# A change to a kernel

A Trainium2 kernel in Tile for eight cores. Each change is traced through the code before it is run; then its result is given, and at the end why.

## The inputs

From the reference program:

~~~python
kernel_name = 'mk_sandwich_d2_jaxref_r8_40702d'
~~~

The reference program's inputs, by name, type and shape, before any split over the cores:

~~~text
L0_attn_hidden_states: bfloat16 [2, 512, 256]
L0_attn_Wq: bfloat16 [256, 2048]
L0_attn_Wk: bfloat16 [256, 2048]
L0_attn_Wv: bfloat16 [256, 2048]
L0_attn_Wo: bfloat16 [2048, 256]
L0_attn_bo: bfloat16 [256]
L0_ffn_router_w: bfloat16 [256, 8]
L0_ffn_gate_w: bfloat16 [8, 256, 256]
L0_ffn_up_w: bfloat16 [8, 256, 256]
L0_ffn_down_w: bfloat16 [8, 256, 256]
L0_ffn_shared_gate_w: bfloat16 [256, 256]
L0_ffn_shared_up_w: bfloat16 [256, 256]
L0_ffn_shared_down_w: bfloat16 [256, 256]
L1_attn_Wqkv: bfloat16 [256, 384]
L1_attn_bqkv: bfloat16 [384]
L1_attn_Wo: bfloat16 [256, 256]
L1_attn_bo: bfloat16 [256]
L1_ffn_router_w: bfloat16 [256, 8]
L1_ffn_gate_w: bfloat16 [8, 256, 256]
L1_ffn_up_w: bfloat16 [8, 256, 256]
L1_ffn_down_w: bfloat16 [8, 256, 256]
L1_ffn_shared_gate_w: bfloat16 [256, 256]
L1_ffn_shared_up_w: bfloat16 [256, 256]
L1_ffn_shared_down_w: bfloat16 [256, 256]
~~~

## The kernel

This version passes the check below.

~~~python
from concourse import mybir
import concourse.bass as bass
from contextlib import ExitStack
F32 = mybir.dt.float32
BF = mybir.dt.bfloat16
FH = mybir.dt.float16
ALU = mybir.AluOpType
ACT = mybir.ActivationFunctionType
ET = mybir.EngineType
G = [list(range(8))]
EPS = 1e-5
KVS = 1.0 / 16.0
GU = (4, 6, 8, 10, 11, 12)
def input_shard_spec():
    hs = ("core_b", "hbm")
    return {
        "L0_attn_hidden_states": ("core_a", None, None),
        "L0_attn_Wk": (None, hs),
        "L0_attn_Wv": (None, hs),
    }
def kernel(tc, ins, outs):
    with tc.manual_schedule(engines={ET.PE, ET.Activation, ET.DVE, ET.Pool}):
        body(tc, ins, outs)
def body(tc, ins, outs):
    nc = tc.nc
    V, S, T, P, SY = nc.vector, nc.scalar, nc.tensor, nc.gpsimd, nc.sync
    with ExitStack() as ctx:
        cst = ctx.enter_context(tc.sbuf_pool(name="cst", bufs=1))
        hp_ = ctx.enter_context(tc.sbuf_pool(name="hp", bufs=3))
        def ct(name, shape, dt=FH):
            return cst.tile(shape, dt, name=name)
        pool = {}
        def pt_(name="pa"):
            return pool["p"].tile([128, 512], F32, name=name, tag="r", bufs=pool["n"])
        def keep(name):
            return pool["p"].tile([128, 512], F32, name=name, tag="k" + name, bufs=1)
        x = ins["L0_attn_hidden_states"]
        xb = ct("xb", [128, 4, 256], BF)
        xr = x[0].rearrange("(t p) d -> p t d", p=128)
        SY.dma_start(out=xb[:, 0:2], in_=xr[:, 0:2])
        wkv = ct("wkv", [128, 2, 1024], BF)
        S.dma_start(out=xb[:, 2:4], in_=xr[:, 2:4])
        SY.dma_start(out=wkv[:, :, 0:512], in_=ins["L0_attn_Wk"].rearrange("(k p) n -> p k n", p=128))
        S.dma_start(out=wkv[:, :, 512:1024], in_=ins["L0_attn_Wv"].rearrange("(k p) n -> p k n", p=128))
        wq = ct("wq", [128, 2, 2048], BF)
        SY.dma_start(out=wq[:], in_=ins["L0_attn_Wq"].rearrange("(k p) n -> p k n", p=128))
        wo = ct("wo", [128, 16, 256], BF)
        rwb = ct("rwb", [128, 4, 8], BF)
        for i, L in enumerate(("L0", "L1")):
            SY.dma_start(out=rwb[:, 2 * i:2 * i + 2], in_=ins[L + "_ffn_router_w"].rearrange("(k p) n -> p k n", p=128))
        wqkv = ct("wqkv", [128, 2, 384], BF)
        SY.dma_start(out=wqkv[:], in_=ins["L1_attn_Wqkv"].rearrange("(k p) n -> p k n", p=128))
        SY.dma_start(out=wo[:], in_=ins["L0_attn_Wo"].rearrange("(k p) n -> p k n", p=128))
        brow = ct("brow", [128, 896], BF)
        def load_ffn(L):
            w = {}
            gu = ct(L + "gu", [128, 9, 2, 2, 256], BF)
            dn = ct(L + "dn", [128, 9, 2, 256], BF)
            SY.dma_start(out=gu[:, 8, 0], in_=ins[L + "_ffn_shared_gate_w"].rearrange("(k p) n -> p k n", p=128))
            SY.dma_start(out=gu[:, 8, 1], in_=ins[L + "_ffn_shared_up_w"].rearrange("(k p) n -> p k n", p=128))
            SY.dma_start(out=dn[:, 8], in_=ins[L + "_ffn_shared_down_w"].rearrange("(k p) n -> p k n", p=128))
            for e in range(8):
                for q, nm in ((0, "gate"), (1, "up")):
                    SY.dma_start(out=gu[:, e, q], in_=ins[L + "_ffn_%s_w" % nm][e].rearrange("(k p) n -> p k n", p=128))
                SY.dma_start(out=dn[:, e], in_=ins[L + "_ffn_down_w"][e].rearrange("(k p) n -> p k n", p=128))
            w["gu"], w["dn"] = gu, dn
            return w
        zer = ct("zer", [128, 512], BF)
        V.memset(zer[:], 0.0)
        identf = ct("identf", [128, 128], F32)
        P.memset(identf[:], 0.0)
        P.affine_select(out=identf[:], in_=identf[:], compare_op=ALU.not_equal, fill=1.0, base=0,
                        pattern=[[-1, 128]], channel_multiplier=1)
        junk = ct("junk", [128, 8], F32)
        S.activation(out=junk[:], in_=zer[:, 0:8], func=ACT.Silu)
        mhalf = ct("mhalf", [128, 8], F32)
        V.memset(mhalf[:], -0.5)
        phalf = ct("phalf", [128, 1], F32)
        V.memset(phalf[:], 0.5)
        blk4 = ct("blk4", [128, 4], BF)
        V.memset(blk4[:], 0.0)
        for j in range(4):
            V.memset(blk4[32 * j:32 * j + 32, j:j + 1], 1.0)
        one4 = ct("one4", [4, 1], BF)
        V.memset(one4[:], 1.0)
        stt = ct("stt", [128, 13, 2, 6], F32)
        V.memset(stt[:, :, 1, :], 0.0)
        V.memset(stt[:, :, 1, 2:3], 256 * EPS)
        va = ct("va", [128, 4, 4, 2, 65])
        V.memset(va[:, :, :, :, 64:65], 1.0)
        pid_v = V.partition_id()
        ident = ct("ident", [128, 128])
        nident = ct("nident", [128, 128])
        V.tensor_scalar(out=nident[:], in0=identf[:], scalar1=-1.0, scalar2=None, op0=ALU.mult)
        V.tensor_copy(ident[:], identf[:])
        hident = ct("hident", [128, 128])
        P.memset(brow[:], 0.0)
        iota8 = ct("iota8", [128, 8], F32)
        P.iota(iota8[:], pattern=[[1, 8]], base=0, channel_multiplier=0, allow_small_or_imprecise_dtypes=True)
        stA = ExitStack()
        pool["p"] = stA.enter_context(tc.psum_pool(name="psA", bufs=1))
        pool["n"] = 5
        pool["w"] = "w"
        def warm(n, dep=None, cols=512):
            w = pool["p"].tile([128, 512], F32, name="warm", tag=pool["w"], bufs=pool["n"] if pool["w"] == "r" else 1)
            for i in range(n):
                T.matmul(out=w[0:128 if dep is None else dep.shape[1], 0:cols], lhsT=zer[:, 0:128] if dep is None else dep,
                         rhs=zer[:, 0:cols], start=True, stop=True)
        warm(8)
        si = [0]
        def ln_stats(src, nm, pw=True):
            i = si[0]
            si[0] += 1
            V.bn_stats(out=stt[:, i, 0, :], in_=src)
            mv = ct(nm + "mv", [128, 2], F32)
            V.bn_aggr(out=mv[:], in_=stt[:, i])
            rs = ct(nm + "rs", [128, 1], F32)
            P.tensor_tensor(out=rs[:], in0=mv[:, 1:2], in1=mhalf[:, 0:1], op=ALU.pow)
            return mv, rs
        def transp(dst, src_tiles, eng, nm, dt=FH, idn=None):
            pt = pt_("pt" + nm)
            pv = pt[:].bitcast(dt) if dt != F32 else pt[:]
            n = len(src_tiles)
            for i, s_ in enumerate(src_tiles):
                T.transpose(out=pv[:, i * 128:(i + 1) * 128], in_=s_, identity=(idn or ident)[:])
            if eng is S:
                S.copy(out=dst, in_=pv[:, 0:n * 128])
            else:
                V.tensor_copy(dst, pv[:, 0:n * 128])
        own = pid_v % 4
        b4 = (pid_v // 4) * 4
        mvA = ct("mvA", [128, 4, 2], F32)
        rsA = ct("rsA", [128, 4], F32)
        xn = ct("xn", [128, 4, 256])
        xT = ct("xT", [128, 4, 2, 128])
        def bn(t):
            V.bn_stats(out=stt[:, t, 0, :], in_=xb[:, t])
        def agg(t):
            V.bn_aggr(out=mvA[:, t], in_=stt[:, t])
            if t == 0:
                V.tensor_scalar(out=xn[:, t], in0=xb[:, t], scalar1=mvA[:, t, 0:1], scalar2=None, op0=ALU.subtract)
            else:
                S.activation(out=xn[:, t], in_=xb[:, t], func=ACT.Identity, scale=-1.0, bias=mvA[:, t, 0:1])
            if t % 2:
                P.tensor_tensor(out=rsA[:, t - 1:t + 1], in0=mvA[:, t - 1:t + 1, 1], in1=mhalf[:, 0:2], op=ALU.pow)
        si[0] = 4
        bn(0)
        agg(0)
        bn(1)
        bn(2)
        agg(1)
        bn(3)
        agg(2)
        agg(3)
        ka = ct("ka", [128, 4, 512])
        pkk = [keep("pkk0"), keep("pkk1")]
        pool["n"] = 5
        def trA(t):
            pt = pt_("ptA")
            for k in range(2):
                T.matmul(out=pt[:, k * 128:k * 128 + 128], lhsT=xn[:, t, k * 128:k * 128 + 128], rhs=(nident if t else ident)[:], start=True, stop=True)
            dst = xT[:, t].rearrange("p k n -> p (k n)")
            if t in (1, 2):
                V.tensor_copy(dst, pt[:, 0:256])
            else:
                S.copy(out=dst, in_=pt[:, 0:256])
        def kvproj(t):
            pk = pt_("pk")
            pvs = [pt_("pv")] if t < 3 else [pt_("pv"), pt_("pv")]
            n = 512 // len(pvs)
            for dk in range(2):
                T.matmul(out=pk[:], lhsT=xT[:, t, dk], rhs=wkv[:, dk, 0:512], start=dk == 0, stop=dk == 1)
            for i, p in enumerate(pvs):
                for dk in range(2):
                    T.matmul(out=p[:, 0:n], lhsT=xT[:, t, dk], rhs=wkv[:, dk, 512 + i * n:512 + (i + 1) * n], start=dk == 0, stop=dk == 1)
            S.activation(out=ka[:, t], in_=pk[:], func=ACT.Relu, scale=rsA[:, t:t + 1])
            for i, p in enumerate(pvs):
                dst = va[:, t, i * n // 128:(i + 1) * n // 128, :, 0:64]
                src = p[:, 0:n].rearrange("p (h a w) -> p h a w", a=2, w=64)
                if i:
                    S.activation(out=dst, in_=src, func=ACT.Copy, scale=rsA[:, t:t + 1])
                else:
                    V.tensor_scalar(out=dst, in0=src, scalar1=rsA[:, t:t + 1], scalar2=None, op0=ALU.mult)
        def kvmm(t):
            for h in range(4):
                T.matmul(out=pkk[h // 2][:, (h % 2) * 130:(h % 2) * 130 + 130], lhsT=ka[:, t, h * 128:(h + 1) * 128],
                         rhs=va[:, t, h].rearrange("p a w -> p (a w)"),
                         start=(t == 0 and h % 2 == 0), stop=t == 3, skip_group_check=True)
        SY.dma_start(out=brow[0:1, 0:256], in_=ins["L0_attn_bo"].rearrange("(o n) -> o n", o=1))
        SY.dma_start(out=brow[0:1, 256:640], in_=ins["L1_attn_bqkv"].rearrange("(o n) -> o n", o=1))
        SY.dma_start(out=brow[0:1, 640:896], in_=ins["L1_attn_bo"].rearrange("(o n) -> o n", o=1))
        e0 = ct("e0", [128, 128], BF)
        P.memset(e0[:], 0.0)
        P.memset(e0[0:1], 1.0)
        onesm = ct("onesm", [128, 128], F32)
        P.memset(onesm[:], 1.0 / 256)
        wqp = ct("wqp", [128, 2, 2, 4, 128], BF)
        wkp = ct("wkp", [128, 2, 2, 128], BF)
        bqp = ct("bqp", [128, 2, 4, 128], BF)
        bkp = ct("bkp", [128, 2, 128], BF)
        for t_ in (wqp, wkp, bqp, bkp):
            P.memset(t_[:], 0.0)
        rwf = {}
        rw0 = {}
        trA(0)
        trA(1)
        kvproj(0)
        trA(2)
        kvproj(1)
        trA(3)
        kvmm(0)
        kvproj(2)
        kvmm(1)
        kvproj(3)
        kvmm(2)
        xTo = ct("xTo", [128, 256])
        V.tensor_copy(xTo[:], xT[:, bass.ds(own, 1)].rearrange("p s k n -> p (s k n)"))
        kvmm(3)
        pay = ct("pay", [128, 4, 65])
        kvall = ct("kvall", [128, 8, 260])
        for b in range(2):
            for hh in range(2):
                src = pkk[b][64 * hh:64 * hh + 64, 0:260].rearrange("p (h w) -> p h w", w=130)[:, :, 65 * hh:65 * hh + 65]
                dst = pay[64 * hh:64 * hh + 64, 2 * b:2 * b + 2]
                if b == 0:
                    V.tensor_scalar(out=dst, in0=src, scalar1=KVS, scalar2=None, op0=ALU.mult)
                else:
                    S.mul(out=dst, in_=src, mul=KVS)
        with tc.collective(replica_groups=G, shared_outs=[kvall[:]], sems=1) as cc:
            inc = cc.remote_dma_broadcast_einops(kvall[:], pay[:].rearrange("p h w -> p (h w)"),
                                                 remote_sem=cc.sems[0], repeat="R p f -> S p R f")
            cc.wait_inc(cc.sems[0], inc, acquire=[kvall[:]])
        qT = ct("qT", [128, 16, 128])
        for i in range(4):
            pq = pt_("pq")
            for k in range(4):
                c = i * 4 + k
                for dk in range(2):
                    T.matmul(out=pq[:, k * 128:(k + 1) * 128], lhsT=wq[:, dk, c * 128:(c + 1) * 128],
                             rhs=xTo[:, dk * 128:dk * 128 + 128], start=dk == 0, stop=dk == 1)
            dst = qT[:, 4 * i:4 * i + 4].rearrange("p a b -> p (a b)")
            if i % 2:
                V.tensor_scalar(out=dst, in0=pq[:], scalar1=0.0, scalar2=None, op0=ALU.max)
            else:
                S.activation(out=dst, in_=pq[:], func=ACT.Relu)
        xo = ct("xo", [128, 256], BF)
        V.tensor_copy(xo[:], xb[:, bass.ds(own, 1)].rearrange("p s n -> p (s n)"))
        clipA = ct("clipA", [128, 1], F32)
        V.tensor_copy(clipA[:], mvA[:, bass.ds(own, 1), 1:2].rearrange("p s n -> p (s n)"))
        P.tensor_tensor(out=clipA[:], in0=clipA[:], in1=phalf[:], op=ALU.pow)
        P.tensor_scalar(out=clipA[:], in0=clipA[:], scalar1=1e-6 * KVS, scalar2=None, op0=ALU.mult)
        V.tensor_scalar(out=hident[:], in0=identf[:], scalar1=0.5, scalar2=None, op0=ALU.mult)
        for i, L in enumerate(("L0", "L1")):
            rw0[L] = ct(L + "rw0", [128, 2, 8], F32)
            V.tensor_copy(rw0[L][:], rwb[:, 2 * i:2 * i + 2])
        for dk in range(2):
            for v in range(2):
                P.tensor_copy(wqp[:, dk, v].rearrange("p r (j d) -> p r j d", d=32)[:, :, :, 0:8],
                              wqkv[:, dk, 0:256].rearrange("p (j v r d) -> p v r j d", v=2, r=4, d=8)[:, v])
                P.tensor_copy(wkp[:, dk, v].rearrange("p (j d) -> p j d", d=32)[:, :, 0:8],
                              wqkv[:, dk, 256:320].rearrange("p (j v d) -> p v j d", v=2, d=8)[:, v])
        for v in range(2):
            P.tensor_copy(bqp[0:1, v].rearrange("p r (j d) -> p r j d", d=32)[:, :, :, 0:8],
                          brow[0:1, 256:512].rearrange("p (j v r d) -> p v r j d", v=2, r=4, d=8)[:, v])
            P.tensor_copy(bkp[0:1, v].rearrange("p (j d) -> p j d", d=32)[:, :, 0:8],
                          brow[0:1, 512:576].rearrange("p (j v d) -> p v j d", v=2, d=8)[:, v])
        W0 = load_ffn("L0")
        wo1 = ct("wo1", [128, 2, 256], BF)
        SY.dma_start(out=wo1[:], in_=ins["L1_attn_Wo"].rearrange("(k p) n -> p k n", p=128))
        W1 = load_ffn("L1")
        warm(3)
        kvs = ct("kvs", [128, 16, 65])
        V.tensor_copy(kvs[:].rearrange("p h w -> p (h w)"), kvall[:, bass.ds(b4, 4)].rearrange("p s f -> p (s f)"))
        pn = [pt_("pn0"), pt_("pn1")]
        for c in range(16):
            for hh in range(2):
                sl = slice(64 * hh, 64 * hh + 64)
                T.matmul(out=pn[hh][:, c:c + 1], lhsT=qT[sl, c], rhs=kvs[sl, c, 64:65], start=True, stop=True)
        nrm = ct("nrm", [128, 2, 16], F32)
        for hh in range(2):
            V.tensor_scalar(out=nrm[:, hh], in0=pn[hh][:, 0:16], scalar1=clipA[:], scalar2=None, op0=ALU.max)
        V.reciprocal(nrm[:], nrm[:])
        on = ct("on", [128, 16, 2, 64])
        oT = ct("oT", [128, 16, 128])
        pool["n"] = 5
        pos = {}
        for q2 in range(2):
            pos[q2] = [pt_("po"), pt_("po")]
            for i in range(8):
                c = q2 * 8 + i
                for hh in range(2):
                    sl = slice(64 * hh, 64 * hh + 64)
                    T.matmul(out=pos[q2][hh][:, i * 64:(i + 1) * 64], lhsT=qT[sl, c], rhs=kvs[sl, c, 0:64], start=True, stop=True)
            for hh in range(2):
                if q2 == 1 and hh == 1:
                    for i in range(8):
                        S.activation(out=on[:, 8 + i, 1], in_=pos[1][1][:, i * 64:(i + 1) * 64], func=ACT.Copy, scale=nrm[:, 1, 8 + i:9 + i])
                    continue
                V.tensor_tensor(out=on[:, q2 * 8:q2 * 8 + 8, hh],
                                in0=pos[q2][hh][:].rearrange("p (h w) -> p h w", w=64),
                                in1=nrm[:, hh, q2 * 8:q2 * 8 + 8].unsqueeze(2).to_broadcast([128, 8, 64]), op=ALU.mult)
        warm(3)
        pr = pt_("pr")
        for i, L in enumerate(("L0", "L1")):
            for dk in range(2):
                T.matmul(out=pr[:, 8 * i:8 * i + 8], lhsT=onesm[:], rhs=rw0[L][:, dk], start=dk == 0, stop=dk == 1)
        pw = keep("pkk0")
        T.matmul(out=pw[:, 0:256], lhsT=e0[:], rhs=brow[:, 0:256], start=True, stop=False)
        for c8 in range(2):
            for h_ in range(2):
                pt = pt_("ptO")
                pv = pt[:, 0:256].bitcast(FH)
                for i in range(4):
                    T.transpose(out=pv[:, i * 128:(i + 1) * 128], in_=on[:, c8 * 8 + h_ * 4 + i].rearrange("p a b -> p (a b)"), identity=ident[:])
                dst = oT[:, c8 * 8 + h_ * 4:c8 * 8 + h_ * 4 + 4].rearrange("p a b -> p (a b)")
                if c8 == h_:
                    V.tensor_copy(dst, pv)
                else:
                    S.copy(out=dst, in_=pv)
        for c in range(16):
            T.matmul(out=pw[:, 0:256], lhsT=oT[:, c], rhs=wo[:, c], start=False, stop=c == 15)
        for i, L in enumerate(("L0", "L1")):
            rwf[L] = ct(L + "rwf", [128, 2, 8], F32)
            V.tensor_tensor(out=rwf[L][:], in0=rw0[L][:], in1=pr[:, 8 * i:8 * i + 8].unsqueeze(1).to_broadcast([128, 2, 8]),
                            op=ALU.subtract)
        bq8 = ct("bq8", [128, 2, 4], F32)
        bk2 = ct("bk2", [128, 2], F32)
        bv = ct("bv", [128, 64], F32)
        def gut(q):
            return pool["p"].tile([128, 512], F32, name="gu%d" % q, tag="gu%d" % q, bufs=3 - q)
        def bias_mm():
            pbq = gut(0)
            for v in range(2):
                for r in range(4):
                    T.matmul(out=pbq[:, v * 4 + r:v * 4 + r + 1], lhsT=bqp[:, v, r], rhs=e0[:, 0:1], start=True, stop=True)
                T.matmul(out=pbq[:, 8 + v:9 + v], lhsT=bkp[:, v], rhs=e0[:, 0:1], start=True, stop=True)
            T.matmul(out=pbq[:, 16:80], lhsT=e0[:], rhs=brow[:, 576:640], start=True, stop=True)
            return pbq
        def bias_copy(pbq):
            V.tensor_copy(bq8[:].rearrange("p v r -> p (v r)"), pbq[:, 0:8])
            V.tensor_copy(bk2[:], pbq[:, 8:10])
            V.tensor_copy(bv[:], pbq[:, 16:80])
        def residual(pw_ap, xprev, nm):
            mv, rs = ln_stats(pw_ap, nm)
            xa = ct(nm + "xa", [128, 256], F32)
            V.scalar_tensor_tensor(out=xa[:], in0=pw_ap, scalar=rs[:], in1=xprev, op0=ALU.mult, op1=ALU.add)
            xnew = ct(nm + "x", [128, 256], F32)
            def exact():
                nm_ = ct(nm + "nm", [128, 1], F32)
                P.tensor_tensor(out=nm_[:], in0=mv[:, 0:1], in1=rs[:], op=ALU.mult)
                P.tensor_scalar(out=xnew[:], in0=xa[:], scalar1=nm_[:], scalar2=None, op0=ALU.subtract)
            return xa, xnew, exact
        def moe(xin, exact, W, L, last=False):
            py = keep("py")
            xTf = ct(L + "xTf", [128, 2, 128], F32)
            transp(xTf[:].rearrange("p k n -> p (k n)"), [xin[:, 0:128], xin[:, 128:256]], S, L + "f", F32, identf)
            pl = pt_("pl")
            for dk in range(2):
                T.matmul(out=pl[:, 0:8], lhsT=xTf[:, dk], rhs=rwf[L][:, dk], start=dk == 0, stop=dk == 1)
            mv, rs = ln_stats(xin[:], L + "m")
            exact()
            xnh = ct(L + "xnh", [128, 256])
            V.tensor_scalar(out=xnh[:], in0=xin[:], scalar1=mv[:, 0:1], scalar2=None, op0=ALU.subtract)
            if L == "L0":
                pbq = bias_mm()
                warm(1)
            else:
                warm(2)
            hrs = ct(L + "hrs", [128, 1], F32)
            V.tensor_scalar(out=hrs[:], in0=rs[:], scalar1=0.5, scalar2=None, op0=ALU.mult)
            th8 = ct(L + "th8", [128, 8], F32)
            S.activation(out=th8[:], in_=pl[:, 0:8], func=ACT.Tanh, scale=hrs[:])
            m8 = ct(L + "m8", [128, 8], F32)
            dr = ct(L + "dr", [128, 128])
            V.tensor_scalar(out=dr[:], in0=ident[:], scalar1=rs[:], scalar2=None, op0=ALU.mult)
            pxb = gut(1)
            for dk in range(2):
                T.matmul(out=pxb[:, dk * 128:dk * 128 + 128], lhsT=xnh[:, dk * 128:dk * 128 + 128], rhs=dr[:], start=True, stop=True)
            xTb = ct(L + "xTb", [128, 2, 128])
            S.copy(out=xTb[:].rearrange("p k n -> p (k n)"), in_=pxb[:, 0:256])
            th = ct(L + "th", [128, 8], F32)
            V.max(out=th[:], in_=th8[:])
            dsc = ct(L + "dsc", [128, 128])
            V.scalar_tensor_tensor(out=dsc[:], in0=dr[:], scalar=th[:, 0:1], in1=dr[:], op0=ALU.mult, op1=ALU.add)
            V.max(out=m8[:], in_=pl[:, 0:8])
            pxs = gut(1)
            for dk in range(2):
                T.matmul(out=pxs[:, dk * 128:dk * 128 + 128], lhsT=xnh[:, dk * 128:dk * 128 + 128], rhs=dsc[:], start=True, stop=True)
            xsT = ct(L + "xsT", [128, 2, 128])
            ix = ct(L + "ix", [128, 8], mybir.dt.uint32)
            V.max_index(out=ix[:], in_max=m8[:], in_values=pl[:, 0:8])
            V.tensor_copy(xsT[:].rearrange("p k n -> p (k n)"), pxs[:, 0:256])
            ixf = ct(L + "ixf", [128, 1], F32)
            V.tensor_copy(ixf[:], ix[:, 0:1])
            mask = ct(L + "mask", [128, 8])
            V.tensor_scalar(out=mask[:], in0=iota8[:], scalar1=ixf[:], scalar2=None, op0=ALU.is_equal)
            M = ct(L + "M", [128, 8, 128])
            first = [True]
            pg = {}
            def gu(e, q):
                xt = xTb if e == 8 else xsT
                pg[e, q] = gut(q)
                for f in range(2):
                    for dk in range(2):
                        T.matmul(out=pg[e, q][:, f * 128:f * 128 + 128],
                                 lhsT=W["gu"][:, e, q, dk, f * 128:f * 128 + 128],
                                 rhs=xt[:, dk], start=dk == 0, stop=dk == 1)
            def silu(e):
                sg = hp_.tile([128, 2, 128], FH, name="sg", tag="sg")
                S.activation(out=sg[:].rearrange("p f t -> p (f t)"), in_=pg[e, 0][:, 0:256], func=ACT.Silu, scale=1.0 if e == 8 else 0.5)
                return sg
            def msk(e, sg):
                sm = hp_.tile([128, 2, 128], FH, name="sm", tag="sm")
                V.tensor_tensor(out=sm[:], in0=sg[:], in1=M[:, e].unsqueeze(1).to_broadcast([128, 2, 128]), op=ALU.mult)
                return sm
            def hid(e, sm):
                h = hp_.tile([128, 2, 128], FH, name="h", tag="h")
                if e == 7:
                    for f in range(2):
                        V.tensor_tensor(out=h[:, f], in0=pg[e, 1][:, f * 128:f * 128 + 128], in1=sm[:, f], op=ALU.mult)
                else:
                    V.tensor_tensor(out=h[:].rearrange("p f t -> p (f t)"), in0=pg[e, 1][:, 0:256],
                                    in1=sm[:].rearrange("p f t -> p (f t)"), op=ALU.mult)
                return h
            def down(e, hm):
                for f in range(2):
                    T.matmul(out=py[:, 0:256], lhsT=hm[:, f], rhs=W["dn"][:, e, f], start=first[0], stop=(e == 7 and f == 1))
                    first[0] = False
            def masks(i):
                pm = pt_("pm")
                for e in range(4):
                    T.matmul(out=pm[:, e * 128:e * 128 + 128], lhsT=mask[:, i * 4 + e:i * 4 + e + 1].to_broadcast([128, 128]),
                             rhs=hident[:], start=True, stop=True)
                return pm
            def mcopy(i, pm):
                S.copy(out=M[:, i * 4:i * 4 + 4].rearrange("p e t -> p (e t)"), in_=pm[:])
            gu(8, 0)
            gu(8, 1)
            if L == "L0":
                bias_copy(pbq)
            gu(0, 0)
            gu(0, 1)
            sg8 = silu(8)
            pm0 = masks(0)
            hm8 = hid(8, sg8)
            mcopy(0, pm0)
            gu(1, 0)
            gu(1, 1)
            sg = silu(0)
            sm = {0: msk(0, sg)}
            down(8, hm8)
            gu(2, 0)
            sg = silu(1)
            pm1 = masks(1)
            mcopy(1, pm1)
            hm = hid(0, sm[0])
            sm[1] = msk(1, sg)
            sg = silu(2)
            for e in range(8):
                if e < 6:
                    gu(e + 2, 1)
                if e < 5:
                    gu(e + 3, 0)
                hn = hid(e + 1, sm[e + 1]) if e < 7 else None
                if e < 6:
                    sm[e + 2] = msk(e + 2, sg)
                if e < 5:
                    sg = silu(e + 3)
                down(e, hm)
                hm = hn
            if not last:
                S.activation(out=junk[:], in_=sg[:, 0, 0:8], func=ACT.Exp)
                warm(12)
            return py[:, 0:256]
        x1a, x1, ex1 = residual(pw[:, 0:256], xo[:], "r0")
        warm(6)
        stA.close()
        stM = ExitStack()
        pool["p"] = stM.enter_context(tc.psum_pool(name="psM", bufs=1))
        pool["n"] = 2
        pool["w"] = "r"
        pyo = moe(x1a, ex1, W0, "L0")
        x2a, x2, ex2 = residual(pyo, x1[:], "r1")
        mv, rs = ln_stats(x2a[:], "c")
        ex2()
        stM.close()
        stC = ExitStack()
        psC = stC.enter_context(tc.psum_pool(name="psC", bufs=1))
        pool["w"] = "w"
        pool["p"] = psC
        def psc2(name):
            return psC.tile([128, 1024], F32, name=name, tag="psc", bufs=3)
        xc = ct("xc", [128, 256])
        V.tensor_scalar(out=xc[:], in0=x2a[:], scalar1=mv[:, 0:1], scalar2=None, op0=ALU.subtract)
        drc = ct("drc", [128, 128])
        V.tensor_scalar(out=drc[:], in0=ident[:], scalar1=rs[:], scalar2=None, op0=ALU.mult)
        xcT = ct("xcT", [128, 2, 128])
        pxc = psc2("pxc")
        for dk in range(2):
            T.matmul(out=pxc[:, dk * 128:dk * 128 + 128], lhsT=xc[:, dk * 128:dk * 128 + 128], rhs=drc[:], start=True, stop=True)
        V.tensor_copy(xcT[:].rearrange("p k n -> p (k n)"), pxc[:, 0:256])
        kvp = ct("kvp", [128, 320])
        qc = ct("qc", [128, 2, 4, 128])
        def qproj(v, tiles):
            for r2 in range(2):
                for r in range(2):
                    for dk in range(2):
                        T.matmul(out=tiles[r2][:, r * 128:r * 128 + 128], lhsT=wqp[:, dk, v, 2 * r2 + r], rhs=xcT[:, dk],
                                 start=dk == 0, stop=dk == 1)
                V.tensor_tensor(out=qc[:, v, 2 * r2:2 * r2 + 2], in0=tiles[r2].rearrange("p (r t) -> p r t", r=2),
                                in1=bq8[:, v, 2 * r2:2 * r2 + 2].unsqueeze(2).to_broadcast([128, 2, 128]), op=ALU.add)
        pk2 = psc2("pk2")
        pk3 = psc2("pk3")
        def qtiles():
            return [psC.tile([128, 512], F32, name="qt" + t, tag=t, bufs=1)[:, 0:256] for t in ("av", "w")]
        qproj(0, qtiles())
        for v in range(2):
            for dk in range(2):
                T.matmul(out=(pk3 if v else pk2)[:, 0:128], lhsT=wkp[:, dk, v], rhs=xcT[:, dk], start=dk == 0, stop=dk == 1)
            S.activation(out=kvp[:, v * 128:v * 128 + 128], in_=(pk3 if v else pk2)[:, 0:128], func=ACT.Identity, bias=bk2[:, v:v + 1])
        for dk in range(2):
            T.matmul(out=pk2[:, 512:576], lhsT=xcT[:, dk], rhs=wqkv[:, dk, 320:384], start=dk == 0, stop=dk == 1)
        V.tensor_tensor(out=kvp[:, 256:320], in0=pk2[:, 512:576], in1=bv[:], op=ALU.add)
        kva = ct("kva", [128, 8, 320])
        with tc.collective(replica_groups=G, shared_outs=[kva[:]], sems=1) as cc:
            inc = cc.remote_dma_broadcast_einops(kva[:], kvp[:], remote_sem=cc.sems[0], repeat="R p f -> S p R f")
            cc.wait_inc(cc.sems[0], inc, acquire=[kva[:]])
        v9 = ct("v9", [128, 4, 8, 9])
        kc = ct("kc", [128, 4, 2, 128])
        SCL = 1.0 / (8.0 ** 0.5)
        units = [(kt, v, jp) for kt in range(4) for v in range(2) for jp in range(2)]
        def scores(u):
            kt, v, jp = units[u]
            psc = psC.tile([128, 1024], F32, name="psc", tag="psc", bufs=3)
            for i in range(2):
                j = jp * 2 + i
                kk = kvp[32 * j:32 * j + 8, v * 128:v * 128 + 128] if kt == 0 else kc[32 * j:32 * j + 8, kt, v]
                T.matmul(out=psc[:, i * 512:i * 512 + 512], lhsT=kk,
                         rhs=qc[32 * j:32 * j + 8, v].rearrange("p r t -> p (r t)"), start=True, stop=True)
            return psc
        def av_mm(unit, pe, first=False):
            kt, v, jp = unit
            for i in range(2):
                g = (jp * 2 + i) * 2 + v
                for r in range(4):
                    h = 4 * g + r
                    T.matmul(out=av[:, h * 9:h * 9 + 9], lhsT=pe[:, i, r * 128:r * 128 + 128], rhs=v9[:, kt, g],
                             start=first and i == 0 and r == 0, stop=kt == 3, skip_group_check=True)
        sqq = ct("sqq", [128, 2, 512], BF)
        sqk = ct("sqk", [128, 1024], BF)
        mx = ct("mx", [4, 4], F32)
        sf = ct("sf", [4, 1], BF)
        fl = ct("fl", [1, 1], mybir.dt.int32)
        def norm2(i, src):
            pn2 = psC.tile([128, 512], F32, name="pn2", tag="w", bufs=1)
            T.matmul(out=pn2[0:4, :], lhsT=blk4[:], rhs=src, start=True, stop=True)
            V.tensor_reduce(out=mx[:, i:i + 1], in_=pn2[0:4, :], axis=mybir.AxisListType.X, op=ALU.max)
        def guard(step):
            if step == 0:
                for v in range(2):
                    f = qc[:, v].rearrange("p r t -> p (r t)")
                    V.tensor_tensor(out=sqq[:, v], in0=f, in1=f, op=ALU.mult)
                V.tensor_tensor(out=sqk[:, 0:256], in0=kvp[:, 0:256], in1=kvp[:, 0:256], op=ALU.mult)
                f = kc[:, 1:4].rearrange("p k v t -> p (k v t)")
                V.tensor_tensor(out=sqk[:, 256:1024], in0=f, in1=f, op=ALU.mult)
            elif step <= 2:
                norm2(step - 1, sqq[:, step - 1])
            elif step <= 4:
                norm2(step - 1, sqk[:, (step - 3) * 512:(step - 2) * 512])
            elif step == 5:
                m2 = ct("m2", [4, 2], F32)
                for i in range(2):
                    V.tensor_reduce(out=m2[:, i:i + 1], in_=mx[:, 2 * i:2 * i + 2], axis=mybir.AxisListType.X, op=ALU.max)
                mp = ct("mp", [4, 1], F32)
                V.tensor_tensor(out=mp[:], in0=m2[:, 0:1], in1=m2[:, 1:2], op=ALU.mult)
                V.tensor_scalar(out=sf[:], in0=mp[:], scalar1=60.0 * 60.0 * 8.0, scalar2=None, op0=ALU.is_le)
                pf = psC.tile([128, 512], F32, name="pf", tag="w", bufs=1)
                T.matmul(out=pf[0:1, 0:1], lhsT=sf[:], rhs=one4[:], start=True, stop=True)
                V.tensor_scalar(out=fl[:], in0=pf[0:1, 0:1], scalar1=3.5, scalar2=None, op0=ALU.is_lt)
        def shifted():
            m32 = ct("m32", [128, 32], F32)
            def kk(kt, j, v):
                return kvp[32 * j:32 * j + 8, v * 128:v * 128 + 128] if kt == 0 else kc[32 * j:32 * j + 8, kt, v]
            for h in range(32):
                g, r = h // 4, h % 4
                j, v = g // 2, g % 2
                psm = psC.tile([128, 1024], F32, name="psm", tag="psc", bufs=3)
                for kt in range(4):
                    T.matmul(out=psm[:, kt * 128:kt * 128 + 128], lhsT=qc[32 * j:32 * j + 8, v, r], rhs=kk(kt, j, v),
                             start=True, stop=True)
                V.tensor_reduce(out=m32[:, h:h + 1], in_=psm[:, 0:512], axis=mybir.AxisListType.X, op=ALU.max)
            mh = ct("mh", [128, 32], BF)
            ml = ct("ml", [128, 32], F32)
            V.tensor_copy(mh[:], m32[:])
            V.tensor_tensor(out=ml[:], in0=m32[:], in1=mh[:], op=ALU.subtract)
            mhf = ct("mhf", [128, 32], F32)
            V.tensor_copy(mhf[:], mh[:])
            nones = ct("nones", [128, 128], BF)
            V.memset(nones[:], -1.0)
            dg = ct("dg", [128, 2, 8, 128], BF)
            for v in range(2):
                for jp in range(2):
                    for i in range(2):
                        for r in range(4):
                            h = 4 * ((jp * 2 + i) * 2 + v) + r
                            for p, src in enumerate((mhf, ml)):
                                V.tensor_scalar(out=dg[:, p, i * 4 + r], in0=identf[:], scalar1=src[:, h:h + 1], scalar2=None, op0=ALU.mult)
                    for kt in range(4):
                        psc = psC.tile([128, 1024], F32, name="psc", tag="psc", bufs=3)
                        for i in range(2):
                            j = jp * 2 + i
                            o = psc[:, i * 512:i * 512 + 512]
                            T.matmul(out=o, lhsT=kk(kt, j, v), rhs=qc[32 * j:32 * j + 8, v].rearrange("p r t -> p (r t)"),
                                     start=True, stop=False)
                            for p in range(2):
                                T.matmul(out=o, lhsT=nones[:], rhs=dg[:, p, i * 4:i * 4 + 4].rearrange("p r t -> p (r t)"),
                                         start=False, stop=p == 1)
                        pe = hp_.tile([128, 2, 512], BF, name="pe", tag="pe")
                        S.activation(out=pe[:].rearrange("p a b -> p (a b)"), in_=psc[:], func=ACT.Exp, scale=SCL)
                        av_mm((kt, v, jp), pe, first=(v == 0 and jp == 0 and kt == 0))
            S.activation(out=junk[:], in_=zer[:, 0:8], func=ACT.Silu)
        pend = [scores(0), scores(1)]
        qproj(1, qtiles())
        V.memset(v9[:, :, :, 8:9], 1.0)
        V.tensor_copy(v9[:, 0, :, 0:8], kvp[:, 256:320].rearrange("p (g d) -> p g d", d=8))
        for i in range(1, 4):
            sl = bass.ds(b4 + (own + i) % 4, 1)
            V.tensor_copy(kc[:, i].rearrange("p v t -> p (v t)"), kva[:, sl, 0:256].rearrange("p s f -> p (s f)"))
            V.tensor_copy(v9[:, i, :, 0:8], kva[:, sl, 256:320].rearrange("p s (g d) -> p (s g) d", d=8))
        pend.append(scores(2))
        av = psC.tile([128, 512], F32, name="av", tag="av", bufs=1)
        for u in range(16):
            psc = pend.pop(0)
            pe = hp_.tile([128, 2, 512], BF, name="pe", tag="pe")
            S.activation(out=pe[:].rearrange("p a b -> p (a b)"), in_=psc[:], func=ACT.Exp, scale=SCL)
            if u + 3 < 16:
                pend.append(scores(u + 3))
            if u in GU:
                guard(GU.index(u))
            if u in (12, 13):
                warm(2)
            if u == 14:
                warm(1)
            av_mm(units[u], pe, first=u == 0)
        S.activation(out=junk[:], in_=pe[:, 0, 0:8], func=ACT.Silu)
        idx = {ET.PE: T.value_load(fl[:], min_val=0, max_val=1), ET.Activation: S.value_load(fl[:], min_val=0, max_val=1),
               ET.DVE: V.value_load(fl[:], min_val=0, max_val=1)}
        for arm in tc.Switch(idx, 2):
            if arm:
                shifted()
        warm(2)
        stC.close()
        stD = ctx.enter_context(ExitStack())
        rd = ct("rd", [128, 32], F32)
        a3 = av[:, 0:288].rearrange("p (h w) -> p h w", w=9)
        V.reciprocal(rd[:], a3[:, :, 8])
        oc = ct("oc", [128, 32, 8])
        V.tensor_tensor(out=oc[:], in0=a3[:, :, 0:8], in1=rd[:].unsqueeze(2).to_broadcast([128, 32, 8]), op=ALU.mult)
        pool["p"] = stD.enter_context(tc.psum_pool(name="psD", bufs=1))
        pool["w"] = "r"
        ocT = ct("ocT", [128, 2, 128])
        ocf = oc[:].rearrange("p h d -> p (h d)")
        pw2 = pt_("pw2")
        T.matmul(out=pw2[:, 0:256], lhsT=e0[:], rhs=brow[:, 640:896], start=True, stop=False)
        transp(ocT[:].rearrange("p k n -> p (k n)"), [ocf[:, 0:128], ocf[:, 128:256]], V, "oc")
        for k in range(2):
            T.matmul(out=pw2[:, 0:256], lhsT=ocT[:, k], rhs=wo1[:, k], start=False, stop=k == 1)
        x3a, x3, ex3 = residual(pw2[:, 0:256], x2[:], "r2")
        warm(4)
        pyo = moe(x3a, ex3, W1, "L1", last=True)
        mv, rs = ln_stats(pyo, "fin")
        y = ct("finy", [128, 256], F32)
        V.tensor_scalar(out=y[:], in0=pyo, scalar1=mv[:, 0:1], scalar2=None, op0=ALU.subtract)
        fin = ct("fin", [128, 256], BF)
        V.scalar_tensor_tensor(out=fin[:], in0=y[:], scalar=rs[:], in1=x3[:], op0=ALU.mult, op1=ALU.add)
        fall = ct("fall", [128, 8, 256], BF)
        ov = outs[0][:].rearrange("b (t p) d -> p (b t) d", p=128)
        with tc.collective(replica_groups=G, shared_outs=[fall[:]], sems=4) as cc:
            for i in range(4):
                sl = slice(32 * i, 32 * i + 32)
                inc = cc.remote_dma_broadcast_einops(fall[sl], fin[sl], remote_sem=cc.sems[i], repeat="R p f -> S p R f")
            for i, q in enumerate((SY, S, SY, S)):
                sl = slice(32 * i, 32 * i + 32)
                cc.wait_inc(cc.sems[i], inc, acquire=[fall[sl]])
                q.dma_start(out=ov[sl], in_=fall[sl])
~~~

## The check

Each version is built for the chip and then run in the instruction-level simulator with its race detector on. The run must end, and the outputs must be finite and agree with the reference within bounds. A version can fail by a data race, a semaphore race, a deadlock, NaN or inf, wrong values, a read of memory that it has not written, or a refusal by the build. The simulator fills memory that was never written with NaN and refuses most reads of bytes that still belong to an earlier tile. Tile gives a tile its slot at its first write; tiles of one tag take their slots in the order in which the code first writes them, while other ready work may be reordered; a deadlock over slots is found when the kernel is built.

## Change 1, to the kernel above

~~~diff
--- before.py
+++ after.py
@@ -10,7 +10,6 @@
 G = [list(range(8))]
 EPS = 1e-5
 KVS = 1.0 / 16.0
-GU = (4, 6, 8, 10, 11, 12)
 def input_shard_spec():
     hs = ("core_b", "hbm")
     return {
@@ -81,8 +80,8 @@
         V.memset(blk4[:], 0.0)
         for j in range(4):
             V.memset(blk4[32 * j:32 * j + 32, j:j + 1], 1.0)
-        one4 = ct("one4", [4, 1], BF)
-        V.memset(one4[:], 1.0)
+        one1 = ct("one1", [128, 1], BF)
+        V.memset(one1[:], 1.0)
         stt = ct("stt", [128, 13, 2, 6], F32)
         V.memset(stt[:, :, 1, :], 0.0)
         V.memset(stt[:, :, 1, 2:3], 256 * EPS)
@@ -350,51 +349,51 @@
                 P.tensor_tensor(out=nm_[:], in0=mv[:, 0:1], in1=rs[:], op=ALU.mult)
                 P.tensor_scalar(out=xnew[:], in0=xa[:], scalar1=nm_[:], scalar2=None, op0=ALU.subtract)
             return xa, xnew, exact
-        def moe(xin, exact, W, L, last=False):
-            py = keep("py")
-            xTf = ct(L + "xTf", [128, 2, 128], F32)
+        def moe(xin, exact, W, L, last=False, a="", py=None):
+            py = keep("py") if py is None else py
+            xTf = ct(a + L + "xTf", [128, 2, 128], F32)
             transp(xTf[:].rearrange("p k n -> p (k n)"), [xin[:, 0:128], xin[:, 128:256]], S, L + "f", F32, identf)
             pl = pt_("pl")
             for dk in range(2):
                 T.matmul(out=pl[:, 0:8], lhsT=xTf[:, dk], rhs=rwf[L][:, dk], start=dk == 0, stop=dk == 1)
-            mv, rs = ln_stats(xin[:], L + "m")
+            mv, rs = ln_stats(xin[:], a + L + "m")
             exact()
-            xnh = ct(L + "xnh", [128, 256])
+            xnh = ct(a + L + "xnh", [128, 256])
             V.tensor_scalar(out=xnh[:], in0=xin[:], scalar1=mv[:, 0:1], scalar2=None, op0=ALU.subtract)
             if L == "L0":
                 pbq = bias_mm()
                 warm(1)
             else:
                 warm(2)
-            hrs = ct(L + "hrs", [128, 1], F32)
+            hrs = ct(a + L + "hrs", [128, 1], F32)
             V.tensor_scalar(out=hrs[:], in0=rs[:], scalar1=0.5, scalar2=None, op0=ALU.mult)
-            th8 = ct(L + "th8", [128, 8], F32)
+            th8 = ct(a + L + "th8", [128, 8], F32)
             S.activation(out=th8[:], in_=pl[:, 0:8], func=ACT.Tanh, scale=hrs[:])
-            m8 = ct(L + "m8", [128, 8], F32)
-            dr = ct(L + "dr", [128, 128])
+            m8 = ct(a + L + "m8", [128, 8], F32)
+            dr = ct(a + L + "dr", [128, 128])
             V.tensor_scalar(out=dr[:], in0=ident[:], scalar1=rs[:], scalar2=None, op0=ALU.mult)
             pxb = gut(1)
             for dk in range(2):
                 T.matmul(out=pxb[:, dk * 128:dk * 128 + 128], lhsT=xnh[:, dk * 128:dk * 128 + 128], rhs=dr[:], start=True, stop=True)
-            xTb = ct(L + "xTb", [128, 2, 128])
+            xTb = ct(a + L + "xTb", [128, 2, 128])
             S.copy(out=xTb[:].rearrange("p k n -> p (k n)"), in_=pxb[:, 0:256])
-            th = ct(L + "th", [128, 8], F32)
+            th = ct(a + L + "th", [128, 8], F32)
             V.max(out=th[:], in_=th8[:])
-            dsc = ct(L + "dsc", [128, 128])
+            dsc = ct(a + L + "dsc", [128, 128])
             V.scalar_tensor_tensor(out=dsc[:], in0=dr[:], scalar=th[:, 0:1], in1=dr[:], op0=ALU.mult, op1=ALU.add)
             V.max(out=m8[:], in_=pl[:, 0:8])
             pxs = gut(1)
             for dk in range(2):
                 T.matmul(out=pxs[:, dk * 128:dk * 128 + 128], lhsT=xnh[:, dk * 128:dk * 128 + 128], rhs=dsc[:], start=True, stop=True)
-            xsT = ct(L + "xsT", [128, 2, 128])
-            ix = ct(L + "ix", [128, 8], mybir.dt.uint32)
+            xsT = ct(a + L + "xsT", [128, 2, 128])
+            ix = ct(a + L + "ix", [128, 8], mybir.dt.uint32)
             V.max_index(out=ix[:], in_max=m8[:], in_values=pl[:, 0:8])
             V.tensor_copy(xsT[:].rearrange("p k n -> p (k n)"), pxs[:, 0:256])
-            ixf = ct(L + "ixf", [128, 1], F32)
+            ixf = ct(a + L + "ixf", [128, 1], F32)
             V.tensor_copy(ixf[:], ix[:, 0:1])
-            mask = ct(L + "mask", [128, 8])
+            mask = ct(a + L + "mask", [128, 8])
             V.tensor_scalar(out=mask[:], in0=iota8[:], scalar1=ixf[:], scalar2=None, op0=ALU.is_equal)
-            M = ct(L + "M", [128, 8, 128])
+            M = ct(a + L + "M", [128, 8, 128])
             first = [True]
             pg = {}
             def gu(e, q):
@@ -485,6 +484,7 @@
         ex2()
         stM.close()
         stC = ExitStack()
+        psV = ctx.enter_context(tc.psum_pool(name="psV", bufs=1))
         psC = stC.enter_context(tc.psum_pool(name="psC", bufs=1))
         pool["w"] = "w"
         pool["p"] = psC
@@ -512,7 +512,7 @@
         pk2 = psc2("pk2")
         pk3 = psc2("pk3")
         def qtiles():
-            return [psC.tile([128, 512], F32, name="qt" + t, tag=t, bufs=1)[:, 0:256] for t in ("av", "w")]
+            return [p.tile([128, 512], F32, name="qt" + t, tag=t, bufs=1)[:, 0:256] for p, t in ((psV, "av"), (psC, "w"))]
         qproj(0, qtiles())
         for v in range(2):
             for dk in range(2):
@@ -546,37 +546,25 @@
                     h = 4 * g + r
                     T.matmul(out=av[:, h * 9:h * 9 + 9], lhsT=pe[:, i, r * 128:r * 128 + 128], rhs=v9[:, kt, g],
                              start=first and i == 0 and r == 0, stop=kt == 3, skip_group_check=True)
-        sqq = ct("sqq", [128, 2, 512], BF)
-        sqk = ct("sqk", [128, 1024], BF)
-        mx = ct("mx", [4, 4], F32)
-        sf = ct("sf", [4, 1], BF)
         fl = ct("fl", [1, 1], mybir.dt.int32)
-        def norm2(i, src):
-            pn2 = psC.tile([128, 512], F32, name="pn2", tag="w", bufs=1)
-            T.matmul(out=pn2[0:4, :], lhsT=blk4[:], rhs=src, start=True, stop=True)
-            V.tensor_reduce(out=mx[:, i:i + 1], in_=pn2[0:4, :], axis=mybir.AxisListType.X, op=ALU.max)
+        AX = mybir.AxisListType
+        mq = ct("mq", [128, 2], F32)
+        mk = ct("mk", [128, 2, 2], F32)
+        pr8 = ct("pr8", [128, 2, 4], BF)
         def guard(step):
             if step == 0:
-                for v in range(2):
-                    f = qc[:, v].rearrange("p r t -> p (r t)")
-                    V.tensor_tensor(out=sqq[:, v], in0=f, in1=f, op=ALU.mult)
-                V.tensor_tensor(out=sqk[:, 0:256], in0=kvp[:, 0:256], in1=kvp[:, 0:256], op=ALU.mult)
-                f = kc[:, 1:4].rearrange("p k v t -> p (k v t)")
-                V.tensor_tensor(out=sqk[:, 256:1024], in0=f, in1=f, op=ALU.mult)
-            elif step <= 2:
-                norm2(step - 1, sqq[:, step - 1])
-            elif step <= 4:
-                norm2(step - 1, sqk[:, (step - 3) * 512:(step - 2) * 512])
-            elif step == 5:
-                m2 = ct("m2", [4, 2], F32)
-                for i in range(2):
-                    V.tensor_reduce(out=m2[:, i:i + 1], in_=mx[:, 2 * i:2 * i + 2], axis=mybir.AxisListType.X, op=ALU.max)
-                mp = ct("mp", [4, 1], F32)
-                V.tensor_tensor(out=mp[:], in0=m2[:, 0:1], in1=m2[:, 1:2], op=ALU.mult)
-                V.tensor_scalar(out=sf[:], in0=mp[:], scalar1=60.0 * 60.0 * 8.0, scalar2=None, op0=ALU.is_le)
+                V.tensor_reduce(out=mq[:], in_=qc[:].rearrange("p v r t -> p v (r t)"), axis=AX.X, op=ALU.max, apply_absolute_value=True)
+                V.tensor_reduce(out=mk[:, 0], in_=kvp[:, 0:256].rearrange("p (v t) -> p v t", v=2), axis=AX.X, op=ALU.max, apply_absolute_value=True)
+                V.tensor_reduce(out=mk[:, 1], in_=kc[:, 1:4].rearrange("p k v t -> p v k t"), axis=AX.XY, op=ALU.max, apply_absolute_value=True)
+                V.tensor_tensor(out=mk[:, 0], in0=mk[:, 0], in1=mk[:, 1], op=ALU.max)
+                V.tensor_tensor(out=mq[:], in0=mq[:], in1=mk[:, 0], op=ALU.mult)
+                V.tensor_tensor(out=pr8[:], in0=mq[:].unsqueeze(2).to_broadcast([128, 2, 4]), in1=blk4[:].unsqueeze(1).to_broadcast([128, 2, 4]), op=ALU.mult)
+            else:
                 pf = psC.tile([128, 512], F32, name="pf", tag="w", bufs=1)
-                T.matmul(out=pf[0:1, 0:1], lhsT=sf[:], rhs=one4[:], start=True, stop=True)
-                V.tensor_scalar(out=fl[:], in0=pf[0:1, 0:1], scalar1=3.5, scalar2=None, op0=ALU.is_lt)
+                T.matmul(out=pf[0:1, 0:8], lhsT=one1[:], rhs=pr8[:].rearrange("p v j -> p (v j)"), start=True, stop=True)
+                pmx = ct("pmx", [1, 1], F32)
+                V.tensor_reduce(out=pmx[:], in_=pf[0:1, 0:8], axis=AX.X, op=ALU.max)
+                V.tensor_scalar(out=fl[:], in0=pmx[:], scalar1=60.0 * 8.0 ** 0.5, scalar2=None, op0=ALU.is_gt)
         def shifted():
             m32 = ct("m32", [128, 32], F32)
             def kk(kt, j, v):
@@ -584,7 +572,7 @@
             for h in range(32):
                 g, r = h // 4, h % 4
                 j, v = g // 2, g % 2
-                psm = psC.tile([128, 1024], F32, name="psm", tag="psc", bufs=3)
+                psm = pt_("psm")
                 for kt in range(4):
                     T.matmul(out=psm[:, kt * 128:kt * 128 + 128], lhsT=qc[32 * j:32 * j + 8, v, r], rhs=kk(kt, j, v),
                              start=True, stop=True)
@@ -606,17 +594,16 @@
                             for p, src in enumerate((mhf, ml)):
                                 V.tensor_scalar(out=dg[:, p, i * 4 + r], in0=identf[:], scalar1=src[:, h:h + 1], scalar2=None, op0=ALU.mult)
                     for kt in range(4):
-                        psc = psC.tile([128, 1024], F32, name="psc", tag="psc", bufs=3)
+                        pe = hp_.tile([128, 2, 512], BF, name="pe", tag="pe")
                         for i in range(2):
                             j = jp * 2 + i
-                            o = psc[:, i * 512:i * 512 + 512]
+                            o = pt_("psh")[:]
                             T.matmul(out=o, lhsT=kk(kt, j, v), rhs=qc[32 * j:32 * j + 8, v].rearrange("p r t -> p (r t)"),
                                      start=True, stop=False)
                             for p in range(2):
                                 T.matmul(out=o, lhsT=nones[:], rhs=dg[:, p, i * 4:i * 4 + 4].rearrange("p r t -> p (r t)"),
                                          start=False, stop=p == 1)
-                        pe = hp_.tile([128, 2, 512], BF, name="pe", tag="pe")
-                        S.activation(out=pe[:].rearrange("p a b -> p (a b)"), in_=psc[:], func=ACT.Exp, scale=SCL)
+                            S.activation(out=pe[:, i], in_=o, func=ACT.Exp, scale=SCL)
                         av_mm((kt, v, jp), pe, first=(v == 0 and jp == 0 and kt == 0))
             S.activation(out=junk[:], in_=zer[:, 0:8], func=ACT.Silu)
         pend = [scores(0), scores(1)]
@@ -628,51 +615,56 @@
             V.tensor_copy(kc[:, i].rearrange("p v t -> p (v t)"), kva[:, sl, 0:256].rearrange("p s f -> p (s f)"))
             V.tensor_copy(v9[:, i, :, 0:8], kva[:, sl, 256:320].rearrange("p s (g d) -> p (s g) d", d=8))
         pend.append(scores(2))
-        av = psC.tile([128, 512], F32, name="av", tag="av", bufs=1)
+        av = psV.tile([128, 512], F32, name="av", tag="av", bufs=1)
         for u in range(16):
             psc = pend.pop(0)
             pe = hp_.tile([128, 2, 512], BF, name="pe", tag="pe")
             S.activation(out=pe[:].rearrange("p a b -> p (a b)"), in_=psc[:], func=ACT.Exp, scale=SCL)
             if u + 3 < 16:
                 pend.append(scores(u + 3))
-            if u in GU:
-                guard(GU.index(u))
+            if u in (5, 9):
+                guard(u // 9)
+            if u == 12:
+                idx = {ET.DVE: V.value_load(fl[:], min_val=0, max_val=1), ET.Pool: P.value_load(fl[:], min_val=0, max_val=1),
+                       ET.PE: T.value_load(fl[:], min_val=0, max_val=1), ET.Activation: S.value_load(fl[:], min_val=0, max_val=1)}
             if u in (12, 13):
                 warm(2)
             if u == 14:
                 warm(1)
             av_mm(units[u], pe, first=u == 0)
         S.activation(out=junk[:], in_=pe[:, 0, 0:8], func=ACT.Silu)
-        idx = {ET.PE: T.value_load(fl[:], min_val=0, max_val=1), ET.Activation: S.value_load(fl[:], min_val=0, max_val=1),
-               ET.DVE: V.value_load(fl[:], min_val=0, max_val=1)}
-        for arm in tc.Switch(idx, 2):
-            if arm:
-                shifted()
         warm(2)
         stC.close()
         stD = ctx.enter_context(ExitStack())
-        rd = ct("rd", [128, 32], F32)
-        a3 = av[:, 0:288].rearrange("p (h w) -> p h w", w=9)
-        V.reciprocal(rd[:], a3[:, :, 8])
-        oc = ct("oc", [128, 32, 8])
-        V.tensor_tensor(out=oc[:], in0=a3[:, :, 0:8], in1=rd[:].unsqueeze(2).to_broadcast([128, 32, 8]), op=ALU.mult)
         pool["p"] = stD.enter_context(tc.psum_pool(name="psD", bufs=1))
         pool["w"] = "r"
-        ocT = ct("ocT", [128, 2, 128])
-        ocf = oc[:].rearrange("p h d -> p (h d)")
-        pw2 = pt_("pw2")
-        T.matmul(out=pw2[:, 0:256], lhsT=e0[:], rhs=brow[:, 640:896], start=True, stop=False)
-        transp(ocT[:].rearrange("p k n -> p (k n)"), [ocf[:, 0:128], ocf[:, 128:256]], V, "oc")
-        for k in range(2):
-            T.matmul(out=pw2[:, 0:256], lhsT=ocT[:, k], rhs=wo1[:, k], start=False, stop=k == 1)
-        x3a, x3, ex3 = residual(pw2[:, 0:256], x2[:], "r2")
-        warm(4)
-        pyo = moe(x3a, ex3, W1, "L1", last=True)
-        mv, rs = ln_stats(pyo, "fin")
-        y = ct("finy", [128, 256], F32)
-        V.tensor_scalar(out=y[:], in0=pyo, scalar1=mv[:, 0:1], scalar2=None, op0=ALU.subtract)
         fin = ct("fin", [128, 256], BF)
-        V.scalar_tensor_tensor(out=fin[:], in0=y[:], scalar=rs[:], in1=x3[:], op0=ALU.mult, op1=ALU.add)
+        def rest(a):
+            rd = ct(a + "rd", [128, 32], F32)
+            a3 = av[:, 0:288].rearrange("p (h w) -> p h w", w=9)
+            V.reciprocal(rd[:], a3[:, :, 8])
+            oc = ct(a + "oc", [128, 32, 8])
+            V.tensor_tensor(out=oc[:], in0=a3[:, :, 0:8], in1=rd[:].unsqueeze(2).to_broadcast([128, 32, 8]), op=ALU.mult)
+            ocT = ct(a + "ocT", [128, 2, 128])
+            ocf = oc[:].rearrange("p h d -> p (h d)")
+            pw2 = pt_("pw2")
+            T.matmul(out=pw2[:, 0:256], lhsT=e0[:], rhs=brow[:, 640:896], start=True, stop=False)
+            transp(ocT[:].rearrange("p k n -> p (k n)"), [ocf[:, 0:128], ocf[:, 128:256]], V, "oc")
+            for k in range(2):
+                T.matmul(out=pw2[:, 0:256], lhsT=ocT[:, k], rhs=wo1[:, k], start=False, stop=k == 1)
+            x3a, x3, ex3 = residual(pw2[:, 0:256], x2[:], a + "r2")
+            warm(4)
+            pyo = moe(x3a, ex3, W1, "L1", last=True, a=a, py=av)
+            mv, rs = ln_stats(pyo, a + "fin")
+            y = ct(a + "finy", [128, 256], F32)
+            V.tensor_scalar(out=y[:], in0=pyo, scalar1=mv[:, 0:1], scalar2=None, op0=ALU.subtract)
+            V.scalar_tensor_tensor(out=fin[:], in0=y[:], scalar=rs[:], in1=x3[:], op0=ALU.mult, op1=ALU.add)
+        s0 = si[0]
+        for arm in tc.Switch(idx, 2):
+            si[0] = s0
+            if arm:
+                shifted()
+            rest("ab"[arm])
         fall = ct("fall", [128, 8, 256], BF)
         ov = outs[0][:].rearrange("b (t p) d -> p (b t) d", p=128)
         with tc.collective(replica_groups=G, shared_outs=[fall[:]], sems=4) as cc:
~~~

### Trace

1. Hunks in order.
 - `GU` goes.
 - `one4` [4,1] becomes `one1` [128,1] BF.
 - `moe` gains `a` and `py`; its SBUF names take the prefix `a`.
 - Pool `psV` opens on `ctx` before `psC`; tag "av" moves there (`qtiles`, `av`).
 - The guard: `sqq`, `sqk`, `mx`, `sf`, `norm2` are replaced by `mq`, `mk`, `pr8`, `pmx`, with `pf` in tag "w".
 - `shifted` takes `pt_` tiles (tag "r") instead of tag "psc", with `pe` written in halves.
 - The loop calls the guard at u = 5 and 9; four `value_load`s move to u = 12.
 - The tail becomes `rest(a)`, called in both arms of the `Switch`; `fin` is allocated outside.

2. Removed names. `GU` was read only by `if u in GU` and `GU.index(u)`; both go. `one4` was read only by the old `pf` matmul. `sqq`, `sqk`, `mx` and `sf` have no remaining reader. `blk4` stays and is still written by V memsets over all 128 partitions before the guard. Closed by the diff's own lines.

3. PSUM space. During `psC`, tag "psc" is [128,1024] F32 = 4 KiB = 2 banks, times 3 = 6; "w" is 1; "av" in `psV` is 1. The total is 8 of 8. During `psD`: "r" with `pool["n"]` = 2 gives 2, "gu0" 3, "gu1" 2, which is 7, plus `psV` 1, which is 8. Does `keep("py")` add a ninth? `py = keep("py") if py is None else py` with `py=av` does not create it. `psV` is entered after `stM.close()` and below `psC`, so `stC.close()` leaves it standing; nesting holds.

4. SBUF growth. Per arm: xTf 1024, xnh 512, dr 256, xTb 512, dsc 256, xsT 512, M 2048, xa 1024, x 1024, oc 512, ocT 512, y 1024 bytes; about 9 KiB for the second copy, against 4 KiB freed from `sqq` and `sqk`. Large residents include `gu`+`dn` 2 × 27648 = 55296, wkv 4096, wq 8192, wo 8192, kvall 4160, kva 5120 and fall 4096. The kernel sits below the 208 KiB usable that the Trainium skill's SBUF page gives.

5. Names repeated between arms. `cst` has bufs=1, so would a second tile under one name wait on the first? `rest("ab"[arm])` gives "ard"/"brd", "aoc"/"boc", "ar2xa"/"br2xa", "aL1M"/"bL1M", "afinmv"/"bfinmv". Inside `moe` every `ct` carries `a`, and `residual` builds from `nm`. `sg`, `sm`, `h` rotate in `hp` with 3 slots. `mh`, `dg`, `m32` occur only in arm 1. No clash remains.

6. Stats index. `si[0]` runs 4 (r0), 5 (L0m), 6 (r1), 7 (c), so `s0` = 8; an arm takes 8, 9, 10 of 13. `si[0] = s0` resets it for arm 1. The `stt[:, i, 1]` halves are memset for all 13. In bounds.

7. Guard, step 0 at u = 5 (`u // 9` = 0). `mq` [128,2] reduces `qc` viewed (128, 2, 512); both v halves are written by `qproj(0)` and `qproj(1)`. `mk[:, 0]` reduces `kvp[:, 0:256]` as (128, 2, 128). `mk[:, 1]` reduces `kc[:, 1:4]` as p v k t over XY: steps 128, 256, 1 with counts 2, 3, 128, giving [128,2]. Is `kc[:, 0]` read unwritten? The slice starts at 1, and the i = 1..3 copies write all of it. Rows 32j+8 to 32j+31 are products of zero-padded `wqp`/`wkp` with zero biases, hence 0 and not NaN. `pr8` = (128,2,1→4) × (128,1→2,4), written whole.

8. Guard, step 1 at u = 9. lhsT [128,1], rhs [128,8], out [1,8]: legal, both BF, one bank. VectorE reads that PSUM region as its sole tensor input; `fl` int32 lies in SBUF. Meaning: per (v, j) the sum over d of max|q_d|·max|k_d| bounds every |q·k|. With SCL = 1/√8, the limit 60·√8 bounds the exponent at 60. `is_gt` gives 1 for the unsafe case; formerly `pf < 3.5` also gave 1 when unsafe. Polarity holds, and bf16 rounding of `pr8` moves the limit under one percent, far from exp overflow in BF or F32.

9. Tag "w" order: `qtw`, `qtw`, `pf` (u = 9), `warm` (u = 12, 13, 14), final `warm`. `pf` is released by V's reduce, which needs only PE's matmul, which needs `pr8` from u = 5. PE's `value_load` at u = 12 waits on V's `fl`, issued at u = 9. V's work between has inputs from PE instructions issued earlier. No cycle.

10. Loads of `fl`. Four engines read a [1,1] SBUF int32, all after V's write; Pool may read SBUF. A DVE read after a DVE write needs a wait, by the Trainium skill's VectorE page; Tile generates it since `fl` is a tile. `idx` now names Pool, which matters because `ln_stats` and `exact` issue P instructions inside the arms. `rest` issues on T, V, S and P only; no SY instruction falls inside.

11. `shifted` in arm 1: `psm` [128,512] holds 4 × 128 columns, in "r" slots of `psD`, which is opened before the Switch. `o = pt_("psh")[:]` is one bank: start matmul, two accumulating, then ACT reads into `pe[:, i]`. Trips: (v 0, jp 0, kt 0) is first and clears `av`; trip 16 is (1, 1, 3). Both `pe` halves are written before `av_mm`. Two slots rotate, with V as releaser for `psm` and ACT for `psh`, so no stall for ever.

12. `py=av`. `rd` and `oc` read columns 0:288; then `down` writes `av[:, 0:256]` with `start=first[0]`. Can the clear hit unread data? `oc` feeds `ocT`, `pw2`, `x3a`, and the whole MoE depends on that, so every `down` follows by data. By the Trainium skill's PSUM page the first matmul clears the bank's bits and overwrites, so old attention sums are not added. The last `ln_stats` and `y` read 0:256, all written.

13. `fin`: first written inside an arm, read by the collective after. Both arms write all [128,256], and neither leaves stale bytes. Slots of "r", "gu0", "gu1" taken in arm 0 are reused in arm 1; the join of arm clocks lies in Tile, which owns all semaphores, and the printed lines do not expose it. First consumers of `W1` and `wo1` DMAs also now sit in the arms; each arm reads them itself, so each arm's own waits cover them.

14. "r" within an arm: `pw2`, `ptoc`, warm, `ptL1f`, `pl`, warm, `pm`, `pm`. `warm(2)` after `pl` takes the slot freed by the S copy of `ptL1f`; `pm0` takes warm's and `pm1` takes `pl`'s, whose last reader `max_index` is issued before the masks. Two slots suffice.

15. No fault follows from the lines. The riskiest new access is the collective's read of `fin` after a two-arm first write, closed by both arms running `out=fin[:]` whole under Tile's tracking; next is `av` as `py`, closed by data flow in step 12. The remaining doubt is builder handling of large arms with DMA waits and pool reuse. The forecast is a pass.

Verdict before the run: it passes the check (chance of passing: 76 in 100).

### Result

The version passed the check.

## Why change 1 passed

A near version deadlocked:

~~~text
concourse.bass_interp.DeadlockException: Deadlock detected!
Tile py_1218 (needed by I-1313, InstMatmult from kernel.py::426) is waiting for a slot of tag 'av' of pool 'psV' (bufs=1); all of that tag's slots are held by av_927.
If the tiles on a line above must be live at the same time, raise bufs= for their tag or give some of them another tag.
Core 0, ins I-1314, InstMatmult from kernel.py::426 deadlocked waiting for instruction I-1313, InstMatmult from kernel.py::426 to start in instruction I-1314
Core 0, ins I-1316, InstMatmult from kernel.py::404 deadlocked waiting for instruction I-1314, InstMatmult from kernel.py::426 to start in instruction I-1316
[cut]
~~~

From that version to this one:

~~~diff
--- before.py
+++ after.py
@@ -655,5 +655,5 @@
             x3a, x3, ex3 = residual(pw2[:, 0:256], x2[:], a + "r2")
             warm(4)
-            pyo = moe(x3a, ex3, W1, "L1", last=True, a=a, py=psV.tile([128, 512], F32, name="py", tag="av", bufs=1))
+            pyo = moe(x3a, ex3, W1, "L1", last=True, a=a, py=av)
             mv, rs = ln_stats(pyo, a + "fin")
             y = ct(a + "finy", [128, 256], F32)
~~~

The riskiest spot is the one-slot tag "av" of `psV`. The attention tile `av` holds that slot: the main loop's `av_mm` writes it, `shifted()` writes it again in arm 1, and `rest` reads it through `a3` in both arms. The MoE also needs a bank to accumulate in, and the other tags leave none: "r" takes 2, "gu0" 3, "gu1" 2 and "av" 1, which is all 8.

`pyo = moe(x3a, ex3, W1, "L1", last=True, a=a, py=av)` reuses the tile itself, so no second tile asks for the slot. Ordering then comes from tracked accesses: each `down` depends through `ocT`, `pw2` and `x3a` on the reads of `a3`, and `start=first[0]` on the first `down` clears the bank's bits, so old sums are overwritten.

The near version asked for a new tile there: `py=psV.tile([128, 512], F32, name="py", tag="av", bufs=1)`. Its message says `py_1218` waits for tag 'av' of pool 'psV' while `av_927` holds every slot. The message does not say what keeps `av_927` held; likely it is the other arm's use of `av`, which falls after the first arm's `py` in the code. The rule, one live tile per slot of a tag, comes from the message.

On a chip. No chip run of this version is shown, and a pass in the simulator leaves that open.

The trace in hindsight. The forecast was right; step 12 with step 3 decided it, since `py=av` makes no new tile and the first `down` overwrites.

Inexact: step 1, "four `value_load`s move to u = 12". Three move, and the one on Pool is new, as step 10 has it.

Not settled: step 14, "`pm0` takes warm's and `pm1` takes `pl`'s". The printed lines give the order of the tiles of tag "r" (`pw2`, `ptoc`, warm of 4, `ptL1f`, `pl`, warm of 2, `pm0`, `pm1`), but not which of two free slots a tile gets. `mask` depends on `max_index`, the last reader of `pl`, so `pl`'s slot can be free by the masks, and the warm tile has no reader; the finding stands whichever slot `pm0` gets.

Step 13 left slot reuse between arms to Tile, an unseen part; the pass settles that for these tags. The near message shows that the doubt was real for "av", which step 12 tested for data order only, not for a tile held across both arms.

To carry over. When code that allocates PSUM tiles moves into Switch arms, check for each tag whether a tile made before the Switch still holds the only slot that an arm asks for; passing the live tile itself avoids the request, provided its old contents are read before the first overwriting matmul.
